# Two transformer layers with attention and top-2 mixture-of-experts feed-forward

A Trainium2 kernel in raw Bass, and a series of changes to it. Each change is traced through the code, then its result is given.

Each layer runs attention, adds a projection and then sends every token to two experts; layer 1 has a dense MLP in between. Attention buffers live in the scope `att` and feed-forward buffers in the scope `ff`, which opens after `att` has closed and reuses its bytes. In the expert part Pool scatters rows into `grouped`, TensorE multiplies tiles of rows by split high and low weights, ScalarE converts and scales, VectorE makes low halves, and Pool scatters the results into `residual` with an add. Tile counts and offsets are read at run time from `plan`, and Pool, VectorE, ScalarE and TensorE loop over the tiles of a rank with `Fori`. Order between engines, and where needed between instructions of one engine, comes from named semaphores with counted waits.

## The inputs

The reference program's inputs, by name, type and shape:

~~~text
x: float32 [1, 32, 32, 384]
L0_conv_qkv_w: float32 [1152, 384]
L0_conv_qkv_b: float32 [1152]
L0_conv_proj_w: float32 [384, 384]
L0_conv_proj_b: float32 [384]
L0_ffn_gate_w: float32 [8, 384]
L0_ffn_gate_b: float32 [8]
L0_ffn_w_fc: float32 [8, 1536, 384]
L0_ffn_b_fc: float32 [8, 1536]
L0_ffn_w_proj: float32 [8, 384, 1536]
L0_ffn_b_proj: float32 [8, 384]
L1_conv_wq: float32 [384, 384]
L1_conv_bq: float32 [384]
L1_conv_wk: float32 [384, 384]
L1_conv_bk: float32 [384]
L1_conv_wv: float32 [384, 384]
L1_conv_bv: float32 [384]
L1_conv_wo: float32 [384, 384]
L1_conv_bo: float32 [384]
L1_conv_attn_biases: float32 [12, 2]
L1_conv_ln1_g: float32 [384]
L1_conv_ln1_b: float32 [384]
L1_conv_ln3_g: float32 [384]
L1_conv_ln3_b: float32 [384]
L1_conv_w1: float32 [384, 1536]
L1_conv_b1: float32 [1536]
L1_conv_w2: float32 [1536, 384]
L1_conv_b2: float32 [384]
L1_ffn_gate_w: float32 [384, 6]
L1_ffn_gate_b: float32 [6]
L1_ffn_w1: float32 [6, 384, 1536]
L1_ffn_b1: float32 [6, 1536]
L1_ffn_w2: float32 [6, 1536, 384]
L1_ffn_b2: float32 [6, 384]
~~~

## The kernel

This version passes the check below. Parts that the changes do not touch are left out, as marked.

~~~python
from contextlib import ExitStack
from itertools import groupby
import numpy as np
import concourse.bass as bass
from concourse import mybir
F32 = mybir.dt.float32
F32R = mybir.dt.float32r
BF16 = mybir.dt.bfloat16
U32 = mybir.dt.uint32
I32 = mybir.dt.int32
ALU = mybir.AluOpType
ACT = mybir.ActivationFunctionType
AX = mybir.AxisListType
P = 128
T = 1024
C = 384
META = 4
W = C + META
F = 1536
NT = T // P
NC_ = C // P
NF = F // P
H = 12
D = C // H
HPC = P // D
SCALE = float(D) ** -0.5
HALF = 512
NH = T // HALF
S = 32
V = P // S
ROPE = 8
E0, E1 = 8, 6
EM = 8
TOP = 2
WIDE = 384
NB = WIDE // P
RANK_N = ((320, 256, 320, 320, 256, 256, 256, 256), (384, 256, 384, 384, 320, 320))
NARROW = 256
TILES = EM + TOP * T // NARROW
MOST = T // NARROW
ROWS = TILES + MOST + 2
REGION = T + NARROW
SLOTS = EM * REGION + WIDE
HALVES = 2
TH = NT // HALVES
QT = T // NARROW
CLEARS = 4
H_RING = 3
QUARTER = 256
NQ = T // QUARTER
HEADS = (0, 4, 8, 1, 2, 3, 5, 6, 7, 9, 10, 11)
DONE_AT = (5, 8, 11)
POOL_HEADS = 2
ROW_DMAS = 4 * (HPC - 1) - (POOL_HEADS - 1)
GROUP = 4
NG = NF // GROUP
ROW_MAX = 96
XN_RING = 4
P_RING = 4
PAIR_RING = 2
PART = T // HPC
EVACS = 2 * HPC
PAIRS = H * NT // 2 - 1
LEAD = 13
NEG = 2
# ... lines 66 to 77 left out
def maxima_at(u):
    return 1 + (u % NT == 0)
# ... lines 80 to 85 left out
ALONE_FROM = alone_from()
def scores_at(u):
    return 0 if u >= ALONE_FROM and (u - ALONE_FROM) % 2 else 4
def program(nc, a, out, ctx):
    def sb(name, shape, dt=F32, where=ctx):
        return where.enter_context(nc.sbuf_tensor(name, shape, dt))
    def sem(name):
        return ctx.enter_context(nc.semaphore(name))
    grouped = [nc.dram_tensor(f"grouped{n}", (SLOTS, W), F32, kind="Internal").ap() for n in range(2)]
    residual = [nc.dram_tensor("residual0", (T + P, C), F32, kind="Internal").ap(), out]
    LN_PE = {0: 0, 1: NT, 3: 2 * NT, 4: 3 * NT, 5: 4 * NT}
    BY_HALVES = (1, 4, 5)
    ROOTS = {k: sum(2 if j in BY_HALVES else 1 for j in range(k)) for k in range(6)}
    XN = {0: 0, 1: NT, 3: 2 * NT, 4: 3 * NT, 5: 4 * NT}
# ... lines 100 to 129 left out
    ones_b = sb("ones_b", [P, P], BF16)
    ones = sb("ones", [P, P])
    lanes = sb("lanes", [P, EM])
    region = sb("region", [P, EM])
    ranked = sb("ranked", [P, 2, 3 + MOST, EM])
    tile_no = sb("tile_no", [1, ROWS])
    nothing = sb("nothing", [P, NB, META])
    attT = xT
    with ExitStack() as att:
        q_stack = sb("q_stack", [P, H, T], F32R, att)
        k_stack = sb("k_stack", [P, H, T], F32R, att)
        v_tok = sb("v_tok", [P, NT, C], F32, att)
        b_o = sb("b_o", [P, C], F32, att)
        ones_v = sb("ones_v", [P, D], F32, att)
# ... lines 144 to 160 left out
    with ExitStack() as ff:
# ... lines 162 to 165 left out
        w2_hi = sb("w2_hi", [P, NF, C], F32R, ff)
        w2_lo = sb("w2_lo", [P, NF, C], F32R, ff)
        h_hi = sb("h_hi", [P, NF, WIDE], F32R, ff)
        h_lo = sb("h_lo", [P, NF, WIDE], F32R, ff)
        x_tile = sb("x_tile", [P, NB, W], F32, ff)
        whose = sb("whose", [P, NB, META], F32, ff)
        same = sb("same", [P, NB], F32, ff)
        gate = sb("gate", [P, NB], F32, ff)
        turn_of = sb("turn_of", [P, NB], F32, ff)
        tokens_out = sb("tokens_out", [P, NB], I32, ff)
        pick = sb("pick", [P, TOP, NT, EM], F32, ff)
        routed = sb("routed", [P, NT, EM], BF16, ff)
        place = sb("place", [P, NT, EM], F32, ff)
# ... lines 179 to 208 left out
    bank = ctx.enter_context(nc.psum_tensor("bank", [P, 8, HALF], F32))
    G = {}
    def named(name):
        if name not in G:
            G[name] = sem(name)
        return G[name]
    EACH = {"qk_mm": NT, "qk": NT, "qk_tr": NT, "hi": NT, "lo": NT, "v_mm": NT, "v": NT,
# ... lines 216 to 218 left out
            "att": NC_ * NT, "proj": NT, "proj_add": NT, "bo": NT}
    def since(n, name, value):
        return named(name), n * EACH[name] + value
    loads = {}
    block = ctx.enter_context(nc.Block())
    @block.sync
    def _(sp):
        def load(name, dst, src):
            sp.dma_start(dst, src).then_inc(named(name), 16)
            loads[name] = loads.get(name, 0) + 16
        def attention_weights(n, pre):
# ... lines 230 to 232 left out
        def stacks(n, pre):
            for qr in range(NQ):
                sp.wait_ge(*since(n, "lo", 2 * (qr + 1)))
                tok = slice(qr * QUARTER, (qr + 1) * QUARTER)
                for j in range(HPC):
                    done = named(f"{pre}stack{qr % 2}" if j else f"{pre}first{qr % 2}")
                    by_pool = j < POOL_HEADS
                    for stack, block_at, kind in ((q_stack, 1, 1), (q_stack, 2, 0), (k_stack, 2, 3),
                                                  (k_stack, 1, 2))[:3 if by_pool else 4]:
                        sp.dma_start(stack[D * block_at:D * block_at + D, j:H:HPC, tok].bitcast(F32),
                                     stage[D * j:D * j + D, qr % 2, kind, :, :].bitcast(F32)).then_inc(done, 16)
            for i in range(2):
                sp.wait_ge(named(f"{pre}first{i}"), 16 * 3 * NQ // 2)
                sp.wait_ge(named(f"{pre}stack{i}"), 16 * ROW_DMAS * NQ // 2)
            for by in ("act_rows", "pool_rows"):
                sp.wait_ge(*since(n, by, 2 * NT))
            load("w_o", w_o[:, :, :], a[f"{pre}wo"].rearrange("(c p) n -> p c n", p=P))
            for h in range(H):
                sp.wait_ge(*since(n, "shift", h + 1))
                sp.dma_start(q_stack[ROW_MAX:ROW_MAX + 1, HEADS[h], :].rearrange("p (t q) -> p t q", t=NT).bitcast(F32),
                             shift[:, h % 2, :].bitcast(F32)).then_inc(named(f"{pre}shifted{h % 2}"), 16)
        def weights(n, pre, index, w1_src, w2_src):
            if index:
                sp.wait_ge(named(f"{pre}w1_lo"), NG * index)
            sp.dma_start(w1[:, :, :], w1_src.rearrange("(c p) n -> p c n", p=P)).then_inc(named(f"{pre}w1_in"), 16)
            if index:
                sp.wait_ge(named(f"{pre}w2_lo"), NG * index)
            sp.dma_start(w2[:, :, :], w2_src.rearrange("(c p) n -> p c n", p=P)).then_inc(named(f"{pre}w2_in"), 16)
        def later_experts(n, pre, n_e):
            src1 = a[f"{pre}w1"].rearrange("e k n -> (e k) n")
            src2 = a[f"{pre}w2"].rearrange("e k n -> (e k) n")
            sp.wait_ge(named("plan"), n + 1)
            for r in range(1, n_e):
                lane = sp.value_load(plan[0:1, 3, r:r + 1], min_val=0, max_val=n_e - 1)
                weights(n, pre, n + r, src1[bass.ds(lane * C, C), :], src2[bass.ds(lane * F, F), :])
        def put_residual(n, pre):
            for half in range(NH):
                of_half = slice(half * NT // NH, (half + 1) * NT // NH)
                sp.wait_ge(named("b2_add"), NT * n + (half + 1) * NT // NH)
                sp.dma_start(residual[n][half * HALF:half * HALF + HALF, :].rearrange("(t p) c -> p t c", p=P),
                             x_res[:, of_half, :]).then_inc(named(f"{pre}put"), 16)
            sp.dma_start(residual[n][T:T + P, :], x_res[:, 0, :]).then_inc(named(f"{pre}put"), 16)
        for half in range(2):
            load("x_in", x_res[:, 4 * half:4 * half + 4, :],
                 a["x"][half * HALF:half * HALF + HALF, :].rearrange("(t p) c -> p t c", p=P))
        load("const", affine[:, :, :, :], a["affine"])
        for n, n_e in enumerate((E0, E1)):
            load("const", w_gate[:, n, :, 0:n_e], a[f"l{n}gate_w"].rearrange("(c p) n -> p c n", p=P))
            load("const", b_gate[:, n, 0:n_e], a[f"l{n}gate_b"].partition_broadcast(P))
        attention_weights(0, "l0")
        stacks(0, "l0")
        sp.wait_ge(*since(0, "pv", H * NT))
        sp.wait_ge(*since(0, "den_mm", PAIRS))
        weights(0, "l0", 0, a["l0w1"][0], a["l0w2"][0])
        sp.wait_ge(*since(0, "proj_add", NT))
        load("ffc", b1[:, :, :], a["b1"])
        load("ffc", b2[:, :], a["l0b2"])
        put_residual(0, "l0")
        later_experts(0, "l0", E0)
        sp.wait_ge(named("all_out"), 1)
        for q in range(NT // 2):
            sp.dma_start(x_res[:, 2 * q:2 * q + 2, :],
# ... lines 295 to 299 left out
        stacks(1, "l1")
        sp.wait_ge(*since(1, "pv", H * NT))
        sp.wait_ge(*since(1, "den_mm", PAIRS))
        weights(1, "l1", 0, a["mlp_w1"], a["mlp_w2"])
        sp.wait_ge(*since(1, "proj_add", NT))
        load("ffc", b1[:, :, :], a["b1"])
        load("ffc", b2[0:1, :], a["mlp_b2"])
        weights(1, "l1", 1, a["l1w1"][0], a["l1w2"][0])
        sp.wait_ge(named("ff_add"), NT)
        load("ffc", b2[0:E1, :], a["l1b2"])
        put_residual(1, "l1")
        later_experts(1, "l1", E1)
        sp.wait_ge(named("all_out"), 2)
    TABLES = 8
    CONST = 16 * 5
    FFC = [32, 64, 80]
    def variate_tables(pool):
        done = named("vt")
        n = [0]
        def step(ins):
            n[0] += 1
            ins.then_inc(done, 1)
            pool.wait_ge(done, n[0])
        pool.wait_ge(named("l1bias"), 16)
        diff, p1, p2, p3 = (variate[:, i, :] for i in (2, 3, 4, 5))
        r1, r2 = (variate[:, i, :] for i in (6, 7))
        step(pool.tensor_tensor(diff, variate[:, 0, :], variate[:, 1, :], ALU.subtract))
        step(pool.tensor_scalar(diff, diff, float(D) ** 0.5, 0.0, ALU.mult, ALU.add))
        pieces = bias_of[:, 0, 0:3 * H].rearrange("p (i h) -> p i h", i=3)
        step(pool.tensor_copy(pieces[:, 0, :], diff))
        step(pool.tensor_copy(p1, pieces[:, 0, :]))
        step(pool.tensor_tensor(r1, diff, p1, ALU.subtract))
        step(pool.tensor_copy(pieces[:, 1, :], r1))
        step(pool.tensor_copy(p2, pieces[:, 1, :]))
        step(pool.tensor_tensor(r2, r1, p2, ALU.subtract))
        step(pool.tensor_copy(pieces[:, 2, :], r2))
        step(pool.tensor_copy(p3, pieces[:, 2, :]))
        own = variate[:, 8, :]
        for i, piece in ((9, p1), (10, p2), (11, p3)):
            lo = V * (i - 9)
            step(pool.affine_select(out=variate[:, i, :], in_=piece, compare_op=ALU.is_ge, fill=0.0, base=-lo,
                                    pattern=[[0, H]], channel_multiplier=1))
            step(pool.affine_select(out=variate[:, i, :], in_=variate[:, i, :], compare_op=ALU.is_ge, fill=0.0,
                                    base=lo + V - 1, pattern=[[0, H]], channel_multiplier=-1))
        step(pool.tensor_tensor(own, variate[:, 9, :], variate[:, 10, :], ALU.add))
        step(pool.tensor_tensor(own, own, variate[:, 11, :], ALU.add))
        step(pool.memset(key_of[:, :], 0.0))
        for i in range(3):
            for v in range(V):
                step(pool.affine_select(out=key_of[:, S * v:S * v + S], in_=key_of[:, S * v:S * v + S],
                                        compare_op=ALU.not_equal, fill=1.0, base=-(V * i + v),
                                        pattern=[[0, S]], channel_multiplier=1))
        for h in range(H):
            pool.tensor_scalar(bias_of[:, h, :], key_of[:, :], own[:, h:h + 1], None,
                               ALU.mult).then_inc(named("bias_of"), 1)
    def tables(pool):
        done = named("tables")
        pool.memset(tri[:, :], 0.0).then_inc(done, 1)
        pool.wait_ge(done, 1)
        pool.affine_select(out=tri[:, :], in_=tri[:, :], compare_op=ALU.is_ge, fill=1.0, base=0,
                           pattern=[[-1, P]], channel_multiplier=1).then_inc(done, 1)
        pool.memset(ones[:, :], 1.0).then_inc(done, 1)
        pool.memset(ones_b[:, :], 1.0).then_inc(done, 1)
        pool.iota(tile_no[:, :], pattern=[[1, ROWS]], base=0, channel_multiplier=0,
                  allow_small_or_imprecise_dtypes=True).then_inc(done, 1)
        pool.memset(rows[:, 0, :], 0.0).then_inc(done, 1)
        pool.wait_ge(done, 6)
        pool.iota(row_token[:, 0:1], pattern=[[0, 1]], base=T, channel_multiplier=1,
                  allow_small_or_imprecise_dtypes=True).then_inc(done, 1)
        rank_tables(pool)
        pool.iota(lanes[:, :], pattern=[[1, EM]], base=0, channel_multiplier=0,
                  allow_small_or_imprecise_dtypes=True).then_inc(done, 1)
        pool.wait_ge(done, TABLES)
    def runs(of):
        start = 0
        for value, group in groupby(of + (of[-1],) * (EM - len(of))):
            n = len(list(group))
            yield value, slice(start, start + n)
            start += n
    def rank_tables(pool):
        done, n = named("ranked"), 0
        for k in range(2):
            pool.iota(ranked[:, k, 0, 1:EM], pattern=[[-1, EM - 1]], base=EM - 2, channel_multiplier=0,
                      allow_small_or_imprecise_dtypes=True).then_inc(done, 1)
            pool.memset(ranked[:, k, 0, 0:1], 2.0e6).then_inc(done, 1)
            n += 2
            for value, of in runs(RANK_N[k]):
                pool.memset(ranked[:, k, 1, of], float(value)).then_inc(done, 1)
                pool.memset(ranked[:, k, 2, of], float(-(-value // P))).then_inc(done, 1)
                n += 2
                for j in range(MOST):
                    pool.memset(ranked[:, k, 3 + j, of], float(value * (j or -1))).then_inc(done, 1)
                    n += 1
        pool.wait_ge(done, n)
    def exchange(pool, n, pre, n_e):
        for half in range(HALVES):
            pool.wait_ge(named("slots"), HALVES * n + half + 1)
            for t in range(TH * half, TH * half + TH):
                for j in range(TOP):
                    pool.indirect_dma_start(grouped[n][:, :], bass.IndirectOffsetOnAxis(ap=slot[:, j, t:t + 1], axis=0),
                                            rows[:, t, :], None).then_inc(named("sent"), 16)
        pool.wait_ge(named("sent"), 16 * TOP * NT * (n + 1))
        loaded, turned = named(f"{pre}x_in"), named(f"{pre}x_tr")
        y_sb, y_out, step = named(f"{pre}y_sb"), named(f"{pre}y_out"), named(f"{pre}whose")
        pool.dma_start(x_tile[:, :, :], grouped[n][0:WIDE, :].rearrange("(b p) c -> p b c", p=P)).then_inc(loaded, 16)
        pool.wait_ge(named("plan"), n + 1)
        PUT = 16
        pool.memset(turn_of[:, :], 0.0).then_inc(named(f"{pre}turn"), 1)
        pool.iota(tokens_out[:, 0:1], pattern=[[0, 1]], base=T, channel_multiplier=1).then_inc(named("dummies"), 1)
        pool.wait_ge(named("dummies"), n + 1)
        pool.wait_ge(named(f"{pre}put"), 16 * 3)
        pool.indirect_dma_start(residual[n][:, :], bass.IndirectOffsetOnAxis(ap=tokens_out[:, 0:1], axis=0),
                                y_tile[:, 0, :], None, compute_op=ALU.add).then_inc(y_out, 16)
        for r in range(n_e):
            n_own = RANK_N[n][r]
            blocks = -(-n_own // P)
            n_tiles = pool.value_load(plan[0:1, 0, r:r + 1], min_val=1, max_val=MOST)
            first = pool.value_load(plan[0:1, 1, r:r + 1], min_val=0, max_val=TILES)
            first_block = pool.value_load(plan[0:1, 2, r:r + 1], min_val=0, max_val=TILES * NB)
            with pool.Fori(0, n_tiles) as i:
                g = first + i
                gb = first_block + i * blocks
                pool.wait_ge(turned, NB * g + NB)
                pool.tensor_tensor(whose[:, :, :], x_tile[:, :, C:W], nothing[:, :, :], ALU.add).then_inc(step, 1)
                row = pool.value_load(plan_rows[0:1, bass.ds(g + 1, 1)], min_val=0, max_val=EM * REGION)
                pool.wait_ge(step, 5 * g + 1)
# ... lines 426 to 433 left out
                pool.wait_ge(step, 5 * g + 2)
                pool.wait_ge(y_out, gb * 16 + PUT)
                pool.tensor_tensor(same[:, :], same[:, :], whose[:, :, 3], ALU.mult).then_inc(step, 1)
                pool.tensor_copy(tokens_out[:, :], whose[:, :, 0]).then_inc(step, 1)
                pool.wait_ge(step, 5 * g + 4)
                pool.tensor_tensor(gate[:, :], same[:, :], whose[:, :, 2], ALU.add).then_inc(step, 1)
                for b in range(blocks):
                    own = min(P, n_own - b * P)
                    pool.wait_ge(y_sb, gb + (b + 1))
                    if b:
                        pool.wait_ge(y_out, gb * 16 + (PUT + 16 * b))
                    pool.wait_ge(named(f"{pre}turn"), gb + (b + 1))
                    pool.tensor_tensor(turn_of[:, :], same[:, :], gate[:, :], ALU.add).then_inc(named(f"{pre}turn"), 1)
                    pool.indirect_dma_start(residual[n][:, :],
                                            bass.IndirectOffsetOnAxis(ap=tokens_out[0:own, b:b + 1], axis=0),
                                            y_tile[0:own, b, :], None, compute_op=ALU.add).then_inc(y_out, 16)
        of_last = pool.value_load(plan[0:1, 0, n_e - 1:n_e], min_val=1, max_val=MOST)
        first = pool.value_load(plan[0:1, 1, n_e - 1:n_e], min_val=0, max_val=TILES)
        first_block = pool.value_load(plan[0:1, 2, n_e - 1:n_e], min_val=0, max_val=TILES * NB)
        pool.wait_ge(loaded, (first + of_last) * 16 + 16)
        pool.wait_ge(y_out, (first_block + of_last * -(-RANK_N[n][n_e - 1] // P)) * 16 + PUT)
        pool.wait_ge(named(f"{pre}turn"), first_block + of_last * -(-RANK_N[n][n_e - 1] // P) + 1)
        pool.tensor_tensor(turn_of[:, :], same[:, :], gate[:, :], ALU.add).then_inc(named("all_out"), 1)
    def low_by_pool(pool, pre, index):
        for i in range(NG):
            own = slice(F // NG * i, F // NG * (i + 1))
            pool.wait_ge(named(f"{pre}w1_hi"), NG * index + i + 1)
            pool.tensor_tensor(w1_lo[:, :, own], w1[:, :, own], w1_hi[:, :, own].bitcast(F32),
                               ALU.subtract).then_inc(named(f"{pre}w1_lo"), 1)
# ... lines 463 to 479 left out
    def _(pool):
        pool.memset(ident[:, :], 0.0).then_inc(named("id0"), 1)
        pool.wait_ge(named("id0"), 1)
        pool.affine_select(out=ident[:, :], in_=ident[:, :], compare_op=ALU.not_equal, fill=1.0, base=0,
                           pattern=[[-1, P]], channel_multiplier=1).then_inc(named("ident"), 1)
        pool.wait_ge(named("ident"), 1)
        tables(pool)
        for n, pre in enumerate(("l0", "l1")):
# ... lines 488 to 509 left out
                                     xT[:, :, tok]).then_inc(named("xT_hi"), 1)
                low_by_pool(pool, pre, 1)
            else:
                pool.wait_ge(named("cleared"), 16 * 2 * CLEARS)
                pool.iota(row_token, pattern=[[P, NT]], base=0, channel_multiplier=1,
                          allow_small_or_imprecise_dtypes=True).then_inc(named("row_token"), 1)
                pool.wait_ge(*since(n, "proj_add", NT))
                pool.memset(nothing[:, :, :], 0.0).then_inc(named("h_zero"), 1)
                pool.memset(h_hi[:, :, NARROW:WIDE].bitcast(F32), 0.0).then_inc(named("h_zero"), 1)
                pool.memset(h_lo[:, :, NARROW:WIDE].bitcast(F32), 0.0).then_inc(named("h_zero"), 1)
                pool.wait_ge(named("row_token"), 1)
                pool.wait_ge(named("h_zero"), 3)
            exchange(pool, n, pre, E1 if n else E0)
    @block.vector
    def _(dve):
# ... lines 525 to 529 left out
        def stats(src, t):
            step(dve.bn_stats(bn_raw[:, t, :], src[:, t, :]))
            dve.bn_aggr(bn_mv[:, t, :], bn_raw[:, t, :]).then_inc(named("stats"), 1)
        def root(k, variance, eps, half=None):
            of = slice(0, NT) if half is None else slice(half * NT // 2, (half + 1) * NT // 2)
            dve.tensor_scalar(var_eps[:, of], variance[:, of], eps, None, ALU.add).then_inc(named("var"), 1)
            dve.wait_ge(named("std"), ROOTS[k] + (half or 0) + 1)
            step(dve.reciprocal(rstd0[:, of], std[:, of]))
            step(dve.tensor_tensor(newton[:, of], rstd0[:, of], rstd0[:, of], ALU.mult))
            step(dve.tensor_tensor(newton[:, of], newton[:, of], var_eps[:, of], ALU.mult))
            step(dve.tensor_scalar(newton[:, of], newton[:, of], -0.5, 1.5, ALU.mult, ALU.add))
            step(dve.tensor_tensor(rstd[:, of], newton[:, of], rstd0[:, of], ALU.mult))
        def normalize_twice(eps, eps_then):
# ... lines 543 to 550 left out
            for t in range(NT):
# ... lines 552 to 556 left out
                ins.then_inc(named("xn"), 1)
        def normalize(k, src, eps, dst=None, half=None):
            tiles_of = range(NT) if half is None else range(half * NT // 2, (half + 1) * NT // 2)
            dve.wait_ge(named("stats"), XN[k] + tiles_of.stop)
            root(k, bn_mv[:, :, 1], eps, half)
            for t in tiles_of:
                if k == 1 and t == 0:
                    dve.wait_ge(named("cleared"), 16 * 2 * CLEARS)
                if dst is None and t >= XN_RING:
                    dve.wait_ge(named("ln_tr"), LN_PE[k] + t - XN_RING + 1)
# ... lines 567 to 569 left out
        def qkv(n, pre):
# ... lines 571 to 573 left out
            for t in range(NT + 1):
# ... lines 575 to 586 left out
                if t:
                    u = t - 1
                    dve.wait_ge(*since(n, "hi", u + 1))
                    if u % 2 == 0 and u >= 4:
                        dve.wait_ge(named(f"{pre}first{u // 2 % 2}"), 16 * 3 * (u // 4))
                        dve.wait_ge(named(f"{pre}stack{u // 2 % 2}"), 16 * ROW_DMAS * (u // 4))
                    for i in range(2):
                        tok = slice(P * (u % 2), P * (u % 2) + P)
# ... lines 595 to 757 left out
        def output_bias(k):
# ... lines 759 to 770 left out
            dve.wait_ge(named("b2_add"), NT * (k + 1))
        def high_weights(pre, index):
            dve.wait_ge(named(f"{pre}w1_in"), 16 * index + 16)
            for i in range(NG):
                own = slice(F // NG * i, F // NG * (i + 1))
                dve.tensor_copy(w1_hi[:, :, own], w1[:, :, own]).then_inc(named(f"{pre}w1_hi"), 1)
                low_weights(pre, index, False, i)
        def low_weights(pre, index, second, only=None):
            for i in range(NG) if only is None else (only,):
                if second:
# ... lines 781 to 789 left out
        def experts(k, pre, n_e):
            def rows_low(g):
                for b in range(NB):
                    own = slice(b * P, b * P + P)
                    dve.wait_ge(named(f"{pre}x_hi"), NB * g + (b + 1))
                    dve.tensor_tensor(xt_lo[:, :, own], bank[:, 3 + b, 0:C].rearrange("p (c q) -> p c q", c=NC_),
                                      xt_hi[:, :, own].bitcast(F32), ALU.subtract).then_inc(named(f"{pre}x_lo"), 1)
            rows_low(0)
            dve.wait_ge(named("plan"), k + 1)
            for r in range(n_e):
                n_tiles = dve.value_load(plan[0:1, 0, r:r + 1], min_val=1, max_val=MOST)
                first = dve.value_load(plan[0:1, 1, r:r + 1], min_val=0, max_val=TILES)
                first_block = dve.value_load(plan[0:1, 2, r:r + 1], min_val=0, max_val=TILES * NB)
                with dve.Fori(0, n_tiles) as i:
                    rows_low(first + i + 1)
                if r + 1 < n_e:
                    high_weights(pre, k + r + 1)
                    for i in range(NG):
                        if i < NG - 1:
                            dve.wait_ge(named(f"{pre}w2_free{i}"), first + n_tiles)
                        else:
                            dve.wait_ge(named(f"{pre}y_mm"), first_block + n_tiles * -(-RANK_N[k][r] // P))
                        if i == 0:
                            dve.wait_ge(named(f"{pre}w2_in"), 16 * (k + r + 1) + 16)
                        own = slice(GROUP * i, GROUP * i + GROUP)
                        dve.tensor_copy(w2_hi[:, own, :], w2[:, own, :]).then_inc(named(f"{pre}w2_hi"), 1)
                        low_weights(pre, k + r + 1, True, i)
# ... lines 817 to 820 left out
        def mlp(normalize_half):
# ... lines 822 to 828 left out
            for q in range(QT):
                for f in range(NF):
                    at = NF * q + f
                    dve.wait_ge(named("hT_hi"), at + 1)
                    dve.tensor_tensor(h_lo[:, f, 0:NARROW], h_tile[:, f % GROUP, 0:NARROW],
                                      h_hi[:, f, 0:NARROW].bitcast(F32), ALU.subtract).then_inc(named("hT_low"), 1)
                if q == QT - 1:
                    normalize_half(0)
                add_outputs(q)
            normalize_half(1)
        def add_outputs(q):
            for t in range(NT // QT * q, NT // QT * (q + 1)):
                dve.wait_ge(named("ff_y"), t + 1)
# ... lines 842 to 868 left out
    @block.scalar
    def _(act):
        def root(k, half=None):
            of = slice(0, NT) if half is None else slice(half * NT // 2, (half + 1) * NT // 2)
            act.wait_ge(named("var"), ROOTS[k] + (half or 0) + 1)
            act.activation(std[:, of], var_eps[:, of], ACT.Sqrt).then_inc(named("std"), 1)
        def to_xT(k, aff=None, between=None):
            if aff is not None:
                act.wait_ge(named("const"), CONST)
            if k in BY_HALVES:
                root(k, 0)
            if between is not None:
                between()
            for t in range(NT):
                if k in BY_HALVES and t == 2:
                    root(k, 1)
                act.wait_ge(named("ln_tr"), LN_PE[k] + t + 1)
                tok = slice(t * P, (t + 1) * P)
                if aff is None:
                    ins = act.activation(xT[:, :, tok], bank[:, t % 4, 0:C].rearrange("p (c q) -> p c q", c=NC_),
                                         ACT.Copy)
                else:
                    for c in range(NC_):
                        ins = act.activation(xT[:, c, tok], bank[:, t % 4, c * P:(c + 1) * P], ACT.Identity,
                                             scale=affine[:, aff, 0, c:c + 1], bias=affine[:, aff, 1, c:c + 1])
                ins.then_inc(named("xT"), 1)
        def high_halves(n, pre):
            for t in range(NT):
                act.wait_ge(*since(n, "qk_tr", t + 1))
                if t % 2 == 0 and t >= 4:
                    act.wait_ge(named(f"{pre}first{t // 2 % 2}"), 16 * 3 * (t // 4))
                    act.wait_ge(named(f"{pre}stack{t // 2 % 2}"), 16 * ROW_DMAS * (t // 4))
                    act.wait_ge(*since(n, "act_rows", 2 * (t - 2)))
                    act.wait_ge(*since(n, "pool_rows", 2 * (t - 2)))
# ... lines 903 to 914 left out
        def softmax(n, pre):
# ... lines 916 to 923 left out
            if not n:
                act.wait_ge(named("tables"), TABLES)
                for to in grouped:
                    for i in range(CLEARS):
                        part = SLOTS // P // CLEARS
                        act.dma_start(to[i * part * P:(i + 1) * part * P, :].rearrange("(t p) c -> p t c", p=P),
                                      rows[:, 0, :].unsqueeze(1).to_broadcast([P, part, W])
                                      ).then_inc(named("cleared"), 16)
            for u in range(H * NT):
                h, kt = divmod(u, NT)
# ... lines 934 to 947 left out
            for i in range(EVACS):
                keep(H - 1, i)
        def high_weights(pre, index, second):
            for i in range(NG):
                if i == 0:
                    act.wait_ge(named(f"{pre}w2_in" if second else f"{pre}w1_in"), 16 * index + 16)
                if second:
                    own = slice(GROUP * i, GROUP * i + GROUP)
                    act.activation(w2_hi[:, own, :], w2[:, own, :], ACT.Copy).then_inc(named(f"{pre}w2_hi"), 1)
                else:
                    own = slice(F // NG * i, F // NG * (i + 1))
                    act.activation(w1_hi[:, :, own], w1[:, :, own], ACT.Copy).then_inc(named(f"{pre}w1_hi"), 1)
        def mlp_gelu():
            act.wait_ge(named("ffc"), FFC[1])
            for q in range(QT):
                for f in range(NF):
                    at = NF * q + f
                    act.wait_ge(named("ff_h"), at + 1)
                    if at >= GROUP:
                        act.wait_ge(named("hT_low"), at - GROUP + 1)
                    act.activation(h_tile[:, f % GROUP, 0:NARROW], bank[:, f % H_RING, 0:NARROW], ACT.Gelu,
                                   bias=b1[:, E0 + E1, f:f + 1]).then_inc(named("ff_g"), 1)
                    act.wait_ge(named("ff_g"), at + 1)
                    act.activation(h_hi[:, f, 0:NARROW], h_tile[:, f % GROUP, 0:NARROW],
                                   ACT.Copy).then_inc(named("hT_hi"), 1)
        def experts(k, pre, n_e, func, row):
            def rows_high(g):
                for b in range(NB):
                    own = slice(b * P, b * P + P)
                    act.wait_ge(named(f"{pre}x_tr"), NB * g + (b + 1))
                    act.activation(xt_hi[:, :, own], bank[:, 3 + b, 0:C].rearrange("p (c q) -> p c q", c=NC_),
                                   ACT.Copy).then_inc(named(f"{pre}x_hi"), 1)
            def gelus(g, n_own, lane):
                for f in range(NF):
                    act.wait_ge(named(f"{pre}h"), g * NF + (f + 1))
                    if f >= GROUP:
                        act.wait_ge(named(f"{pre}h_lo"), g * NF + (f - GROUP + 1))
                    act.activation(h_tile[:, f % GROUP, 0:n_own], bank[:, f % H_RING, 0:n_own], func,
                                   bias=b1[:, bass.ds(lane + row, 1), f]).then_inc(named(f"{pre}g"), 1)
                    act.wait_ge(named(f"{pre}g"), g * NF + (f + 1))
                    act.activation(h_hi[:, f, 0:n_own], h_tile[:, f % GROUP, 0:n_own],
                                   ACT.Copy).then_inc(named(f"{pre}h_hi"), 1)
            rows_high(0)
            act.wait_ge(named("plan"), k + 1)
            for r in range(n_e):
                n_own = RANK_N[k][r]
                blocks = -(-n_own // P)
                n_tiles = act.value_load(plan[0:1, 0, r:r + 1], min_val=1, max_val=MOST)
                first = act.value_load(plan[0:1, 1, r:r + 1], min_val=0, max_val=TILES)
                first_block = act.value_load(plan[0:1, 2, r:r + 1], min_val=0, max_val=TILES * NB)
                lane = act.value_load(plan[0:1, 3, r:r + 1], min_val=0, max_val=n_e - 1)
                with act.Fori(0, n_tiles) as i:
                    g = first + i
                    gb = first_block + i * blocks
                    gelus(g, n_own, lane)
                    rows_high(g + 1)
                    act.wait_ge(named(f"{pre}whose"), 5 * g + 5)
                    act.wait_ge(named(f"{pre}y_out"), gb * 16 + 16)
                    for b in range(blocks):
                        own = min(P, n_own - b * P)
                        act.wait_ge(named(f"{pre}y_mm"), gb + (b + 1))
                        act.activation(y_tile[0:own, b, :], bank[0:own, 6 + b % 2, 0:C], ACT.Copy,
                                       scale=gate[0:own, b:b + 1]).then_inc(named(f"{pre}y_sb"), 1)
        def gap(k):
            for half in range(HALVES):
                of = slice(TH * half, TH * half + TH)
                act.wait_ge(named("gap"), HALVES * k + half + 1)
                act.activation(gates[:, 1, of], gates[:, 0, of], ACT.Exp).then_inc(named("gap_exp"), 1)
# ... lines 1016 to 1027 left out
        high_halves(1, "l1")
        softmax(1, "l1")
        high_weights("l1", 0, False)
        to_xT(4, 1)
        high_weights("l1", 0, True)
        mlp_gelu()
        to_xT(5, between=lambda: high_weights("l1", 1, False))
        gap(1)
        high_weights("l1", 1, True)
        experts(1, "l1", E1, ACT.Gelu, E0)
    @block.tensor
    def _(pe):
        def transposes(k, after=None):
            pe.wait_ge(named("ident"), 1)
            for t in range(NT):
# ... lines 1043 to 1045 left out
            pe.wait_ge(named("xT"), LN_PE[k] + NT)
        def turn(k, t):
            pe.wait_ge(named("xn"), XN[k] + t + 1)
            if t >= 4:
# ... lines 1050 to 1054 left out
        def gate_scores(n, k, n_e, t):
            pe.wait_ge(named("xT"), LN_PE[k] + t + 1)
            if t == 0:
                pe.wait_ge(named("const"), CONST)
            at = t % TH * EM
            for c in range(NC_):
# ... lines 1061 to 1113 left out
        def attention(n, pre):
# ... lines 1115 to 1123 left out
            def maxima(count):
                for _ in range(count):
# ... lines 1126 to 1137 left out
                    if kind == "tile":
                        if h == NC_ and t == 0:
                            for i in range(2):
                                pe.wait_ge(named(f"{pre}stack{i}"), 16 * ROW_DMAS * NQ // 2)
                            for by in ("act_rows", "pool_rows"):
                                pe.wait_ge(*since(n, by, 2 * NT))
# ... lines 1144 to 1219 left out
        def project(n, pre):
            pe.wait_ge(named("w_o"), 16 * (n + 1))
            pe.wait_ge(*since(n, "exp", H * NT))
            for t in range(NT):
                pe.wait_ge(*since(n, "att", NT * (NC_ - 1) + t + 1))
                if t >= 4:
                    pe.wait_ge(*since(n, "proj_add", t - 3))
                for c in range(NC_):
                    ins = pe.matmul(bank[:, t % 4, 0:C], attT[:, c, t * P:(t + 1) * P], w_o[:, c, :],
                                    start=(c == 0), stop=(c == NC_ - 1))
                ins.then_inc(named("proj"), 1)
        def output_bias(k, n_e, ffc):
# ... lines 1232 to 1237 left out
            for t in range(NT):
# ... lines 1239 to 1241 left out
                pe.matmul(bank[:, 6 + t % 2, 0:C], combT[0:n_e, t * P:(t + 1) * P], b2[0:n_e, :],
                          start=True, stop=True).then_inc(named("b2_mm"), 1)
            pe.wait_ge(named("b2_add"), NT * (k + 1))
        def experts(k, pre, n_e):
            def rows_turned(g):
                pe.wait_ge(named(f"{pre}x_in"), g * 16 + 16)
                for b in range(NB):
                    for c in range(NC_):
                        ins = pe.transpose(bank[:, 3 + b, c * P:(c + 1) * P], x_tile[:, b, c * P:(c + 1) * P],
                                           ident[:, :])
                    ins.then_inc(named(f"{pre}x_tr"), 1)
            rows_turned(0)
            pe.wait_ge(named("plan"), k + 1)
            for r in range(n_e):
                n_own = RANK_N[k][r]
                blocks = -(-n_own // P)
                n_tiles = pe.value_load(plan[0:1, 0, r:r + 1], min_val=1, max_val=MOST)
                first = pe.value_load(plan[0:1, 1, r:r + 1], min_val=0, max_val=TILES)
                first_block = pe.value_load(plan[0:1, 2, r:r + 1], min_val=0, max_val=TILES * NB)
                with pe.Fori(0, n_tiles) as i:
                    g = first + i
                    gb = first_block + i * blocks
                    pe.wait_ge(named(f"{pre}x_lo"), NB * g + NB)
                    for f in range(NF):
                        if f % (NF // NG) == 0:
                            pe.wait_ge(named(f"{pre}w1_lo"), NG * (k + r) + f // (NF // NG) + 1)
                        if f >= H_RING:
                            pe.wait_ge(named(f"{pre}g"), g * NF + (f - H_RING + 1))
                        n_mm = 0
                        for w_part, x_part in ((w1_lo, xt_hi), (w1_hi, xt_lo), (w1_hi, xt_hi)):
                            for c in range(NC_):
                                ins = pe.matmul(bank[:, f % H_RING, 0:n_own], w_part[:, c, f * P:(f + 1) * P],
                                                x_part[:, c, 0:n_own], start=(n_mm == 0), stop=(n_mm == 3 * NC_ - 1))
                                n_mm += 1
                        ins.then_inc(named(f"{pre}h"), 1)
                    rows_turned(g + 1)
                    for b in range(blocks):
                        if b >= 2:
                            pe.wait_ge(named(f"{pre}y_sb"), gb + (b - 1))
                        for f in range(NF):
                            if b == 0:
                                if f % GROUP == 0:
                                    pe.wait_ge(named(f"{pre}w2_lo"), NG * (k + r) + f // GROUP + 1)
                                pe.wait_ge(named(f"{pre}h_lo"), g * NF + (f + 1))
                            for h_part, w_part in ((h_lo, w2_hi), (h_hi, w2_lo), (h_hi, w2_hi)):
                                ins = pe.matmul(bank[:, 6 + b % 2, 0:C], h_part[:, f, b * P:b * P + P], w_part[:, f, :],
                                                start=(f == 0 and h_part is h_lo),
                                                stop=(f == NF - 1 and w_part is w2_hi and h_part is h_hi))
                            if b == blocks - 1 and f % GROUP == GROUP - 1 and f < NF - 1:
                                ins.then_inc(named(f"{pre}w2_free{f // GROUP}"), 1)
                        ins.then_inc(named(f"{pre}y_mm"), 1)
        def mlp():
            def hidden(q):
                pe.wait_ge(named("xT_low"), NT // QT * (q + 1))
                tok = slice(q * NARROW, (q + 1) * NARROW)
                for f in range(NF):
# ... lines 1298 to 1329 left out
        project(0, "l0")
        gates_by_halves(0, 1, E0, lambda t: pe.wait_ge(*since(0, "proj_add", t + 5)))
        output_bias(0, E0, FFC[0])
        experts(0, "l0", E0)
# ... lines 1334 to 1336 left out
        project(1, "l1")
        transposes(4, lambda t: pe.wait_ge(*since(1, "proj_add", t + 5)))
        mlp()
        gates_by_halves(1, 5, E1, lambda t: pe.wait_ge(named("ff_g"), QT * NF))
        output_bias(1, E1, FFC[2])
        experts(1, "l1", E1)
def kernel(**inputs):
# ... lines 1344 to 1346 left out
    def turned(w):
        return np.ascontiguousarray(np.swapaxes(w, -1, -2))
    def by_channel(v, n):
        return np.ascontiguousarray(np.moveaxis(v.reshape(v.shape[:-1] + (n, P)), -1, 0))
    pair = np.arange(ROPE, dtype=np.float32)
    angles = np.arange(T, dtype=np.float32)[:, None] / (np.float32(10000.0) ** (np.float32(2.0) * pair / np.float32(D)))
    trig = np.stack([np.cos(angles), np.sin(angles)]).astype(np.float32).reshape(2, NT, P, ROPE).transpose(2, 0, 1, 3)
    arrays = {
        "x": i["x"].reshape(T, C),
        "trig": trig,
        "affine": np.stack([by_channel(np.stack([i["L1_conv_ln1_g"], i["L1_conv_ln1_b"]]), NC_),
                            by_channel(np.stack([i["L1_conv_ln3_g"], i["L1_conv_ln3_b"]]), NC_)], axis=1),
        "l0qkv": turned(i["L0_conv_qkv_w"]), "l0bqkv": i["L0_conv_qkv_b"],
        "l0wo": turned(i["L0_conv_proj_w"]), "l0bo": i["L0_conv_proj_b"],
        "l0gate_w": turned(i["L0_ffn_gate_w"]), "l0gate_b": i["L0_ffn_gate_b"],
# ... lines 1362 to 1373 left out
    aps = {k[3:]: nc.dram_tensor(k, v.shape, mybir.dt.from_np(v.dtype), kind="ExternalInput").ap()
           for k, v in arrays.items()}
    out = nc.dram_tensor("out_x", (T + P, C), F32, kind="ExternalOutput").ap()
# ... lines 1377 to 1380 left out
~~~

## The check

Each version is built for the chip and then run in the instruction-level simulator with its race detector on. The run must end, and the outputs must be finite and agree with the reference within bounds. A version can fail by a data race (a PSUM bank conflict among them), a semaphore race, a deadlock, NaN or inf, wrong values, a read of memory that it has not written, or a refusal by the build. The simulator fills memory that was never written with NaN and refuses most reads of bytes that still belong to an earlier tile.

## Change 1, to the kernel above

~~~diff
--- before.py
+++ after.py
@@ -1,5 +1,4 @@
 from contextlib import ExitStack
-from itertools import groupby
 import numpy as np
 import concourse.bass as bass
 from concourse import mybir
@@ -133,7 +132,6 @@
     region = sb("region", [P, EM])
     ranked = sb("ranked", [P, 2, 3 + MOST, EM])
     tile_no = sb("tile_no", [1, ROWS])
-    nothing = sb("nothing", [P, NB, META])
     attT = xT
     with ExitStack() as att:
         q_stack = sb("q_stack", [P, H, T], F32R, att)
@@ -169,6 +167,7 @@
         h_lo = sb("h_lo", [P, NF, WIDE], F32R, ff)
         x_tile = sb("x_tile", [P, NB, W], F32, ff)
         whose = sb("whose", [P, NB, META], F32, ff)
+        nothing = sb("nothing", [P, NB, META], F32, ff)
         same = sb("same", [P, NB], F32, ff)
         gate = sb("gate", [P, NB], F32, ff)
         turn_of = sb("turn_of", [P, NB], F32, ff)
@@ -276,6 +275,7 @@
             load("x_in", x_res[:, 4 * half:4 * half + 4, :],
                  a["x"][half * HALF:half * HALF + HALF, :].rearrange("(t p) c -> p t c", p=P))
         load("const", affine[:, :, :, :], a["affine"])
+        load("const", ranked[:, :, :, :], a["ranked"].partition_broadcast(P))
         for n, n_e in enumerate((E0, E1)):
             load("const", w_gate[:, n, :, 0:n_e], a[f"l{n}gate_w"].rearrange("(c p) n -> p c n", p=P))
             load("const", b_gate[:, n, 0:n_e], a[f"l{n}gate_b"].partition_broadcast(P))
@@ -311,7 +311,7 @@
         later_experts(1, "l1", E1)
         sp.wait_ge(named("all_out"), 2)
     TABLES = 8
-    CONST = 16 * 5
+    CONST = 16 * 6
     FFC = [32, 64, 80]
     def variate_tables(pool):
         done = named("vt")
@@ -360,37 +360,15 @@
                            pattern=[[-1, P]], channel_multiplier=1).then_inc(done, 1)
         pool.memset(ones[:, :], 1.0).then_inc(done, 1)
         pool.memset(ones_b[:, :], 1.0).then_inc(done, 1)
+        pool.iota(lanes[:, :], pattern=[[1, EM]], base=0, channel_multiplier=0,
+                  allow_small_or_imprecise_dtypes=True).then_inc(done, 1)
         pool.iota(tile_no[:, :], pattern=[[1, ROWS]], base=0, channel_multiplier=0,
                   allow_small_or_imprecise_dtypes=True).then_inc(done, 1)
         pool.memset(rows[:, 0, :], 0.0).then_inc(done, 1)
-        pool.wait_ge(done, 6)
+        pool.wait_ge(done, 7)
         pool.iota(row_token[:, 0:1], pattern=[[0, 1]], base=T, channel_multiplier=1,
                   allow_small_or_imprecise_dtypes=True).then_inc(done, 1)
-        rank_tables(pool)
-        pool.iota(lanes[:, :], pattern=[[1, EM]], base=0, channel_multiplier=0,
-                  allow_small_or_imprecise_dtypes=True).then_inc(done, 1)
         pool.wait_ge(done, TABLES)
-    def runs(of):
-        start = 0
-        for value, group in groupby(of + (of[-1],) * (EM - len(of))):
-            n = len(list(group))
-            yield value, slice(start, start + n)
-            start += n
-    def rank_tables(pool):
-        done, n = named("ranked"), 0
-        for k in range(2):
-            pool.iota(ranked[:, k, 0, 1:EM], pattern=[[-1, EM - 1]], base=EM - 2, channel_multiplier=0,
-                      allow_small_or_imprecise_dtypes=True).then_inc(done, 1)
-            pool.memset(ranked[:, k, 0, 0:1], 2.0e6).then_inc(done, 1)
-            n += 2
-            for value, of in runs(RANK_N[k]):
-                pool.memset(ranked[:, k, 1, of], float(value)).then_inc(done, 1)
-                pool.memset(ranked[:, k, 2, of], float(-(-value // P))).then_inc(done, 1)
-                n += 2
-                for j in range(MOST):
-                    pool.memset(ranked[:, k, 3 + j, of], float(value * (j or -1))).then_inc(done, 1)
-                    n += 1
-        pool.wait_ge(done, n)
     def exchange(pool, n, pre, n_e):
         for half in range(HALVES):
             pool.wait_ge(named("slots"), HALVES * n + half + 1)
@@ -1351,7 +1329,12 @@
     pair = np.arange(ROPE, dtype=np.float32)
     angles = np.arange(T, dtype=np.float32)[:, None] / (np.float32(10000.0) ** (np.float32(2.0) * pair / np.float32(D)))
     trig = np.stack([np.cos(angles), np.sin(angles)]).astype(np.float32).reshape(2, NT, P, ROPE).transpose(2, 0, 1, 3)
+    def for_ranks(of):
+        own = np.array(of + (of[-1],) * (EM - len(of)), np.float32)
+        keys = np.array([2.0e6] + list(range(EM - 2, -1, -1)), np.float32)
+        return np.stack([keys, own, np.ceil(own / P)] + [np.where(j > 0, j, -1) * own for j in range(MOST)])
     arrays = {
+        "ranked": np.stack([for_ranks(of) for of in RANK_N]).astype(np.float32),
         "x": i["x"].reshape(T, C),
         "trig": trig,
         "affine": np.stack([by_channel(np.stack([i["L1_conv_ln1_g"], i["L1_conv_ln1_b"]]), NC_),
~~~

The change loads `ranked` from a host-built array instead of filling it on Pool, issues the `lanes` iota earlier, and allocates `nothing` within the `ff` scope. Two things are to be checked: whether every read of `nothing` in `exchange` finds the zeros of its memset in both layers, and whether every reader of `ranked` is ordered after its load on `const`.

`pool.memset(nothing[:, :, :], 0.0)` stands in the `else:` branch of Pool's layer loop. That branch is layer 0's; the other one ends in `low_by_pool(pool, pre, 1)`, which serves the second `w1` of `l1`. The read is `pool.tensor_tensor(whose[:, :, :], x_tile[:, :, C:W], nothing[:, :, :], ALU.add)`, once per tile in both `exchange` calls.

`with ExitStack() as att:` closes before `with ExitStack() as ff:` opens, so a buffer of `ff` lies on bytes that attention also uses. In layer 0 the memset waits for `proj_add` at 8, after attention, and the reads find zeros. Layer 1 then runs attention again through `stacks(1, "l1")` and `softmax(1, "l1")`, and attention's buffers take those bytes back. The memset belongs to layer 0, so the first `whose` of layer 1 reads attention data where zeros are expected.

For `ranked`, six loads add 6 × 16 = 96 to `const`, which is `CONST`, and `gate_scores` awaits that total. The read of `nothing` in layer 1 decides: its bytes belong to another buffer and the simulator refuses them.

Verdict: it reads memory that it has not written, or goes out of bounds.

Result: the version read memory that it had not written, or went out of bounds.

~~~text
RuntimeError: Attempt to read data for sbuf tensor nothing (id: 64) accessed memory that's potentially conflicting with
  - den (line 90, 
~~~

## Change 2, to the kernel above

~~~diff
--- before.py
+++ after.py
@@ -1,5 +1,4 @@
 from contextlib import ExitStack
-from itertools import groupby
 import numpy as np
 import concourse.bass as bass
 from concourse import mybir
@@ -276,6 +275,7 @@
             load("x_in", x_res[:, 4 * half:4 * half + 4, :],
                  a["x"][half * HALF:half * HALF + HALF, :].rearrange("(t p) c -> p t c", p=P))
         load("const", affine[:, :, :, :], a["affine"])
+        load("const", ranked[:, :, :, :], a["ranked"].partition_broadcast(P))
         for n, n_e in enumerate((E0, E1)):
             load("const", w_gate[:, n, :, 0:n_e], a[f"l{n}gate_w"].rearrange("(c p) n -> p c n", p=P))
             load("const", b_gate[:, n, 0:n_e], a[f"l{n}gate_b"].partition_broadcast(P))
@@ -311,7 +311,7 @@
         later_experts(1, "l1", E1)
         sp.wait_ge(named("all_out"), 2)
     TABLES = 8
-    CONST = 16 * 5
+    CONST = 16 * 6
     FFC = [32, 64, 80]
     def variate_tables(pool):
         done = named("vt")
@@ -360,37 +360,15 @@
                            pattern=[[-1, P]], channel_multiplier=1).then_inc(done, 1)
         pool.memset(ones[:, :], 1.0).then_inc(done, 1)
         pool.memset(ones_b[:, :], 1.0).then_inc(done, 1)
+        pool.iota(lanes[:, :], pattern=[[1, EM]], base=0, channel_multiplier=0,
+                  allow_small_or_imprecise_dtypes=True).then_inc(done, 1)
         pool.iota(tile_no[:, :], pattern=[[1, ROWS]], base=0, channel_multiplier=0,
                   allow_small_or_imprecise_dtypes=True).then_inc(done, 1)
         pool.memset(rows[:, 0, :], 0.0).then_inc(done, 1)
-        pool.wait_ge(done, 6)
+        pool.wait_ge(done, 7)
         pool.iota(row_token[:, 0:1], pattern=[[0, 1]], base=T, channel_multiplier=1,
                   allow_small_or_imprecise_dtypes=True).then_inc(done, 1)
-        rank_tables(pool)
-        pool.iota(lanes[:, :], pattern=[[1, EM]], base=0, channel_multiplier=0,
-                  allow_small_or_imprecise_dtypes=True).then_inc(done, 1)
         pool.wait_ge(done, TABLES)
-    def runs(of):
-        start = 0
-        for value, group in groupby(of + (of[-1],) * (EM - len(of))):
-            n = len(list(group))
-            yield value, slice(start, start + n)
-            start += n
-    def rank_tables(pool):
-        done, n = named("ranked"), 0
-        for k in range(2):
-            pool.iota(ranked[:, k, 0, 1:EM], pattern=[[-1, EM - 1]], base=EM - 2, channel_multiplier=0,
-                      allow_small_or_imprecise_dtypes=True).then_inc(done, 1)
-            pool.memset(ranked[:, k, 0, 0:1], 2.0e6).then_inc(done, 1)
-            n += 2
-            for value, of in runs(RANK_N[k]):
-                pool.memset(ranked[:, k, 1, of], float(value)).then_inc(done, 1)
-                pool.memset(ranked[:, k, 2, of], float(-(-value // P))).then_inc(done, 1)
-                n += 2
-                for j in range(MOST):
-                    pool.memset(ranked[:, k, 3 + j, of], float(value * (j or -1))).then_inc(done, 1)
-                    n += 1
-        pool.wait_ge(done, n)
     def exchange(pool, n, pre, n_e):
         for half in range(HALVES):
             pool.wait_ge(named("slots"), HALVES * n + half + 1)
@@ -877,8 +855,6 @@
                 act.wait_ge(named("const"), CONST)
             if k in BY_HALVES:
                 root(k, 0)
-            if between is not None:
-                between()
             for t in range(NT):
                 if k in BY_HALVES and t == 2:
                     root(k, 1)
@@ -1031,7 +1007,8 @@
         to_xT(4, 1)
         high_weights("l1", 0, True)
         mlp_gelu()
-        to_xT(5, between=lambda: high_weights("l1", 1, False))
+        high_weights("l1", 1, False)
+        to_xT(5)
         gap(1)
         high_weights("l1", 1, True)
         experts(1, "l1", E1, ACT.Gelu, E0)
@@ -1351,7 +1328,12 @@
     pair = np.arange(ROPE, dtype=np.float32)
     angles = np.arange(T, dtype=np.float32)[:, None] / (np.float32(10000.0) ** (np.float32(2.0) * pair / np.float32(D)))
     trig = np.stack([np.cos(angles), np.sin(angles)]).astype(np.float32).reshape(2, NT, P, ROPE).transpose(2, 0, 1, 3)
+    def for_ranks(of):
+        own = np.array(of + (of[-1],) * (EM - len(of)), np.float32)
+        keys = np.array([2.0e6] + list(range(EM - 2, -1, -1)), np.float32)
+        return np.stack([keys, own, np.ceil(own / P)] + [np.where(j > 0, j, -1) * own for j in range(MOST)])
     arrays = {
+        "ranked": np.stack([for_ranks(of) for of in RANK_N]).astype(np.float32),
         "x": i["x"].reshape(T, C),
         "trig": trig,
         "affine": np.stack([by_channel(np.stack([i["L1_conv_ln1_g"], i["L1_conv_ln1_b"]]), NC_),
~~~

The change loads `ranked` from a host-built array instead of filling it on Pool, and runs `high_weights("l1", 1, False)` before `to_xT(5)` rather than inside it. Two things are to be checked: whether every reader of `ranked` is ordered after its load on `const`, and whether the `w1_in` count awaited there can be reached before `root(5, 0)` increments `std`.

Six loads now count on `const`: `affine`, `ranked`, and `w_gate` with `b_gate` for two layers. They add 6 × 16 = 96, which is `CONST`; the Trainium skill's DMA page says that only the full count means the data has landed. `gate_scores` waits for 96 at `t == 0`, before the first gate matmul, and ranking the experts needs those scores, so `ranked` is there. Its values are those of `rank_tables`: keys 2.0e6 and 6 down to 0, row counts, block counts, and multiples with -1 first. In `tables`, the memset of `rows` is increment 7, awaited as 7, and `row_token` makes 8.

`high_weights("l1", 1, False)` waits for `l1w1_in` at 32. SyncE issues that load once `w1_lo` is 3, and those increments follow the `w1_hi` of `high_weights("l1", 0, False)`, which stands before `to_xT(4, 1)`. Nothing in this chain needs the `std` increment of `root(5, 0)`, so VectorE may stand at its `std` wait until `root(5, 0)` follows. `mlp_gelu` has awaited `ff_h` up to 48, so the hidden matmuls have finished with the old `w1_hi`.

Verdict: it passes the check.

Result: the version passed the check.

## Change 3, on top of change 2

~~~diff
--- before.py
+++ after.py
@@ -978,7 +978,7 @@
                     gelus(g, n_own, lane)
                     rows_high(g + 1)
                     act.wait_ge(named(f"{pre}whose"), 5 * g + 5)
-                    act.wait_ge(named(f"{pre}y_out"), gb * 16 + 16)
+                    act.wait_ge(named(f"{pre}y_out"), gb * 16 + 16 * 3)
                     for b in range(blocks):
                         own = min(P, n_own - b * P)
                         act.wait_ge(named(f"{pre}y_mm"), gb + (b + 1))
~~~

The change raises the `y_out` count that ScalarE awaits before writing a tile's `y_tile` blocks from `gb * 16 + 16` to `gb * 16 + 16 * 3`. Two things are to be checked: whether `y_out` can reach that count before this tile's `y_sb` increments, and whether every earlier scatter out of `y_tile` has finished when ScalarE overwrites it.

`y_out` receives 16 from the dummy scatter ahead of the loop and 16 from each block's scatter. Before a tile whose first block is `gb` has stored anything, the most it can hold is 16 × gb + 16. The new wait asks for 16 × gb + 48, which includes two scatters of this very tile.

Take the first tile of layer 0: `gb` is 0, `n_own` is 320, and there are three blocks. ScalarE passes `whose` at 5 and stops, with `y_out` at 16 and 48 wanted. Pool's scatter of block 0 stands behind `pool.wait_ge(y_sb, gb + (b + 1))`, which needs `y_sb` at 1. That increment belongs to ScalarE's activation into `y_tile`, which follows the `y_out` wait. TensorE fills banks 6 and 7 and at `b` = 2 also waits for `y_sb` at 1. The circle is closed.

As for earlier scatters, 16 × gb + 16 already counts the dummy and all `gb` blocks before this tile. The extra 32 protects no older data in `y_tile`, and ScalarE never reaches the overwrite.

Verdict: it deadlocks.

Result: the version deadlocked.

~~~text
DeadlockException: Deadlock detected!
simulate(): machine quiescent with 40 timeline(s) still parked — deadlock:
  core 0 I-13700: parked on DeviceAcquire { device: Engine { engine: PE, component: WAIT_STAGE }, role: OTHER, parts: DeviceParts { mask: 65535, mode: 0 } }
  core 0 I-13700: parked on SemWait { wait: SyncWait { sync_type: semaphore, id: 164, ant_name: Some("l0y_sb"), wait_mode: sem_ge_reg, wait_value: None, wait_reg: Some("PE_tmp_13697") }, receive_overhead_ns: 29 }
  core 0 I-13701: parked on DeviceAcquire { device: Engine { engine: PE, component: WAIT_STAGE }, role: OTHER, parts: DeviceParts { mask: 65535, mode: 0 } }
  core 0 I-13702: parked on DeviceAcquire { device: Engine { engine: PE, component: WAIT_STAGE }, role: OTHER, parts: DeviceParts { mask: 65535, mode: 0 } }
[cut]
~~~

## Change 4, on top of change 2

~~~diff
--- before.py
+++ after.py
@@ -855,6 +855,8 @@
                 act.wait_ge(named("const"), CONST)
             if k in BY_HALVES:
                 root(k, 0)
+            if between is not None:
+                between()
             for t in range(NT):
                 if k in BY_HALVES and t == 2:
                     root(k, 1)
@@ -1007,8 +1009,7 @@
         to_xT(4, 1)
         high_weights("l1", 0, True)
         mlp_gelu()
-        high_weights("l1", 1, False)
-        to_xT(5)
+        to_xT(5, between=lambda: high_weights("l1", 1, False))
         gap(1)
         high_weights("l1", 1, True)
         experts(1, "l1", E1, ACT.Gelu, E0)
~~~

The change restores the `between` call in `to_xT` after `root(k, 0)` and passes `high_weights("l1", 1, False)` through it for `to_xT(5)`, instead of calling that first. Two things are to be checked: whether the `w1_in` wait inside `between` can be met without later ScalarE work, and whether `w1_hi` is rewritten only after the matmuls of `mlp` have read it.

ScalarE's order becomes `mlp_gelu()`, `root(5, 0)`, the conversion, then the tile loop of `to_xT(5)`. `root(5, 0)` waits for `var` at 7 + 1 = 8, which VectorE raises in `normalize_half(0)` once it has passed its `hT_hi` waits up to the last quarter, all served by `mlp_gelu`. The conversion waits for `l1w1_in` at 16 + 16 = 32. SyncE issues that load when `w1_lo` is 3, and those three follow the `w1_hi` increments of `high_weights("l1", 0, False)`, placed before `to_xT(4, 1)`. `root(5, 1)` comes later, at `t == 2`, but this chain does not pass through it.

For `w1_hi`, `mlp_gelu` awaits `ff_h` from 1 to 4 × 12 = 48, one count per hidden block. Matmuls finish in program order and ScalarE's queue is strict FIFO, as the Trainium skill's TensorE page states, so at 48 the old weights have been read and the conversion comes after. Its three increments bring `w1_hi` to 6; `low_by_pool(pool, pre, 1)` awaits 4, 5 and 6, and `experts` gets its `w1_lo` counts 4 to 6.

Verdict: it passes the check.

Result: the version passed the check.
